# A change to a kernel

A Trainium2 kernel in Tile for eight cores. Each change is traced through the code before it is run; then its result is given, and at the end why.

## The inputs

From the reference program:

~~~python
kernel_name = 'mk_seq_preln_d2_jaxref_r8_e689bf'
~~~

The reference program's inputs, by name, type and shape, before any split over the cores:

~~~text
L0_attn_x: bfloat16 [2, 512, 256]
L0_attn_Wq: bfloat16 [3, 256, 256]
L0_attn_Wk: bfloat16 [3, 256, 256]
L0_attn_Wv: bfloat16 [3, 256, 256]
L0_attn_fc_w: bfloat16 [256, 256]
L0_attn_fc_b: bfloat16 [256]
L0_ffn_W_up: bfloat16 [1024, 256]
L0_ffn_W_gate: bfloat16 [1024, 256]
L0_ffn_W_down: bfloat16 [256, 1024]
L1_attn_W_Q: bfloat16 [16, 256, 128]
L1_attn_W_K: bfloat16 [16, 256, 128]
L1_attn_W_V: bfloat16 [16, 256, 128]
L1_attn_W_O: bfloat16 [16, 128, 256]
L1_attn_b_Q: bfloat16 [16, 128]
L1_attn_b_K: bfloat16 [16, 128]
L1_attn_b_V: bfloat16 [16, 128]
L1_attn_b_O: bfloat16 [256]
L1_ffn_weight: bfloat16 [256, 256]
L1_ffn_bias: bfloat16 [256]
~~~

## The kernel

This version passes the check below. Lines that stand in the diff are not repeated here, as marked.

~~~python
from concourse import mybir
import concourse.bass as bass
# ... lines 3 to 8 stand in the diff
MAGIC = 12582912.0
EPS = 1e-5
def input_shard_spec():
    return {
        "L0_attn_x": ("core_a", None, None),
        "L0_ffn_W_up": (ALL, None),
        "L0_ffn_W_gate": (ALL, None),
        "L0_ffn_W_down": (None, ALL),
        "L1_attn_W_Q": (ALL, None, None),
        "L1_attn_W_K": (ALL, None, None),
        "L1_attn_W_V": (ALL, None, None),
        "L1_attn_b_Q": (ALL, None),
        "L1_attn_b_K": (ALL, None),
        "L1_attn_b_V": (ALL, None),
# ... lines 23 to 189 stand in the diff
            V.tensor_scalar(scl[:], scl[:], 1.0 / 262144.0, 1e-8, O.mult, O.add)
            hp = st.tile([128, 8], F32, name="hp")
            V.tensor_scalar(hp[:], scl[:], 0.5, None, O.mult)
            hn = st.tile([128, 8], F32, name="hn")
# ... lines 194 to 357 stand in the diff
~~~

## The check

Each version is built for the chip and then run in the instruction-level simulator with its race detector on. The run must end, and the outputs must be finite and agree with the reference within bounds. A version can fail by a data race, a semaphore race, a deadlock, NaN or inf, wrong values, a read of memory that it has not written, or a refusal by the build. The simulator fills memory that was never written with NaN and refuses most reads of bytes that still belong to an earlier tile. Tile gives a tile its slot at its first write; tiles of one tag take their slots in the order in which the code first writes them, while other ready work may be reordered; a deadlock over slots is found when the kernel is built.

## Change 1, to the kernel above

~~~diff
--- before.py
+++ after.py
@@ -3,6 +3,7 @@
 A = mybir.ActivationFunctionType
 O = mybir.AluOpType
 X = mybir.AxisListType.X
+EN = mybir.EngineType
 BF = mybir.dt.bfloat16
 F32 = mybir.dt.float32
 ALL = ("core_a", "core_b", "hbm")
@@ -23,167 +24,132 @@
     }
 def kernel(tc, ins, outs):
     nc = tc.nc
-    V, S, G, T = nc.vector, nc.scalar, nc.gpsimd, nc.tensor
+    V, S, G, T, SP = nc.vector, nc.scalar, nc.gpsimd, nc.tensor, nc.sync
     out = outs[0]
     groups = [list(range(8))]
+    sq = 1.0 / (128.0 ** 0.5)
     with (
         tc.sbuf_pool(name="cst", bufs=1) as cp,
-        tc.sbuf_pool(name="wk", bufs=4) as wk,
-        tc.sbuf_pool(name="st", bufs=4) as st,
-        tc.psum_pool(name="ps", bufs=5) as ps,
+        tc.sbuf_pool(name="wk", bufs=3) as wk,
+        tc.sbuf_pool(name="st", bufs=6) as st,
+        tc.psum_pool(name="ps", bufs=2) as ps,
+        tc.psum_pool(name="pa", bufs=2) as pa,
         tc.psum_pool(name="pt", bufs=2) as pt,
+        tc.psum_pool(name="pz", bufs=1) as pz,
         tc.psum_pool(name="px", bufs=1) as px,
+        tc.manual_schedule(engines={EN.PE, EN.Activation, EN.DVE, EN.Pool, EN.SP}),
     ):
-        xb = cp.tile([128, 4, 256], BF, name="xb")
-        nc.sync.dma_start(out=xb[:], in_=ins["L0_attn_x"][0].rearrange("(t p) e -> p t e", p=128))
-        wk0 = cp.tile([128, 3, 2, 256], BF, name="wk0")
-        nc.sync.dma_start(out=wk0[:], in_=ins["L0_attn_Wk"].rearrange("h (c p) e -> p h c e", p=128))
-        wq0 = cp.tile([128, 3, 2, 256], BF, name="wq0")
-        nc.sync.dma_start(out=wq0[:], in_=ins["L0_attn_Wq"].rearrange("h (c p) e -> p h c e", p=128))
-        wu = cp.tile([128, 3, 256], BF, name="wu")
-        nc.sync.dma_start(out=wu[:, 0, :], in_=ins["L0_ffn_W_up"][:, :])
-        nc.sync.dma_start(out=wu[:, 1, :], in_=ins["L0_ffn_W_gate"][:, :])
-        nc.sync.dma_start(out=wu[:, 2, :].rearrange("p (c e) -> p c e", c=2), in_=ins["L0_ffn_W_down"].rearrange("(c p) e -> p c e", p=128))
-        fcw = cp.tile([128, 2, 256], BF, name="fcw")
-        nc.sync.dma_start(out=fcw[:], in_=ins["L0_attn_fc_w"].rearrange("(c p) e -> p c e", p=128))
-        wv0 = cp.tile([128, 3, 2, 256], BF, name="wv0")
-        nc.sync.dma_start(out=wv0[:], in_=ins["L0_attn_Wv"].rearrange("h (c p) e -> p h c e", p=128))
-        rows = cp.tile([1, 3, 256], BF, name="rows")
-        nc.sync.dma_start(out=rows[:, 0, :], in_=ins["L0_attn_fc_b"].rearrange("(a e) -> a e", a=1))
-        nc.sync.dma_start(out=rows[:, 1, :], in_=ins["L1_attn_b_O"].rearrange("(a e) -> a e", a=1))
-        nc.sync.dma_start(out=rows[:, 2, :], in_=ins["L1_ffn_bias"].rearrange("(a e) -> a e", a=1))
-        w1 = cp.tile([128, 3, 2, 2, 128], BF, name="w1")
-        for i, n in enumerate(("Q", "K", "V")):
-            nc.sync.dma_start(out=w1[:, i], in_=ins["L1_attn_W_" + n].rearrange("h (c p) e -> p h c e", p=128))
-        b1r = cp.tile([6, 128], BF, name="b1r")
-        for i, n in enumerate(("Q", "K", "V")):
-            nc.sync.dma_start(out=b1r[2 * i:2 * i + 2, :], in_=ins["L1_attn_b_" + n][:, :])
-        wf = cp.tile([128, 2, 256], BF, name="wf")
-        nc.sync.dma_start(out=wf[:], in_=ins["L1_ffn_weight"].rearrange("(c p) e -> p c e", p=128))
-        wo = cp.tile([128, 16, 256], BF, name="wo")
-        nc.sync.dma_start(out=wo[:], in_=ins["L1_attn_W_O"].rearrange("h p e -> p h e"))
+        def c_(shape, dt, name):
+            return cp.tile(shape, dt, name=name)
+        xb = c_([128, 4, 256], BF, "xb")
+        wk0 = [c_([128, 2, 256], BF, f"wk0{h}") for h in range(3)]
+        wq0 = [c_([128, 2, 256], BF, f"wq0{h}") for h in range(3)]
+        wv0 = c_([128, 3, 2, 256], BF, "wv0")
+        fcw = c_([128, 2, 256], BF, "fcw")
+        wu = c_([128, 3, 256], BF, "wu")
+        rows = c_([1, 3, 256], BF, "rows")
+        w1 = c_([128, 3, 2, 2, 128], BF, "w1")
+        b1r = c_([6, 128], BF, "b1r")
+        wf = c_([128, 2, 256], BF, "wf")
+        wo = c_([128, 16, 256], BF, "wo")
+        ident = c_([128, 128], BF, "ident")
+        identf = c_([128, 128], F32, "identf")
+        cmask = c_([128, 128], BF, "cmask")
+        ones_r = c_([1, 128], BF, "ones_r")
+        ones_f = c_([128, 128], F32, "ones_f")
+        epst = c_([128, 2], F32, "epst")
+        dum = c_([128, 4], F32, "dum")
+        sc_my = c_([128, 8], F32, "sc_my")
+        sc_all = c_([128, 8, 8], F32, "sc_all")
+        q_my = c_([128, 512], BF, "q_my")
+        q_all = c_([128, 8, 512], BF, "q_all")
+        d_my = c_([128, 256], BF, "d_my")
+        d_all = c_([128, 8, 256], BF, "d_all")
+        a_my = c_([128, 8, 256], BF, "a_my")
+        a_all = c_([128, 8, 256], BF, "a_all")
+        x_my = c_([128, 256], BF, "x_my")
+        x_all = c_([128, 8, 2, 128], BF, "x_all")
+        z_my = [c_([128, 8, 128], BF, f"z_my{h}") for h in range(2)]
+        z_all = [c_([128, 8, 128], BF, f"z_all{h}") for h in range(2)]
+        o_my = c_([128, 256], BF, "o_my")
+        o_all = c_([128, 8, 256], BF, "o_all")
+        vv = c_([128, 8, 2, 130], BF, "vv")
+        junk = c_([128, 256], BF, "junk")
+        SP.dma_start(out=xb[:], in_=ins["L0_attn_x"][0].rearrange("(t p) e -> p t e", p=128))
+        SP.dma_start(out=wu[:, 0, :], in_=ins["L0_ffn_W_up"][:, :])
+        SP.dma_start(out=wu[:, 1, :], in_=ins["L0_ffn_W_gate"][:, :])
+        SP.dma_start(out=wu[:, 2, :].rearrange("p (c e) -> p c e", c=2), in_=ins["L0_ffn_W_down"].rearrange("(c p) e -> p c e", p=128))
+        for h in range(3):
+            SP.dma_start(out=wk0[h][:], in_=ins["L0_attn_Wk"][h].rearrange("(c p) e -> p c e", p=128))
+            SP.dma_start(out=wq0[h][:], in_=ins["L0_attn_Wq"][h].rearrange("(c p) e -> p c e", p=128))
+        SP.dma_start(out=rows[:, 0, :], in_=ins["L0_attn_fc_b"].rearrange("(a e) -> a e", a=1))
         pid = T.partition_id()
         own = (pid & 3) * 128
         b4 = pid & 4
-        ident = cp.tile([128, 128], BF, name="ident")
+        V.memset(epst[:, 0:1], EPS)
+        V.memset(epst[:, 1:2], EPS * 127.0 * 127.0)
+        V.memset(dum[:], 1.0)
+        S.activation(dum[:, 0:1], dum[:, 0:1], A.Sqrt)
+        V.memset(sc_my[:], 0.0)
         G.memset(ident[:], 1.0)
         G.affine_select(out=ident[:], in_=ident[:], compare_op=O.is_equal, fill=0.0, base=0, pattern=[[-1, 128]], channel_multiplier=1)
-        cmask = cp.tile([128, 128], BF, name="cmask")
         G.memset(cmask[:], 0.0)
         G.affine_select(out=cmask[:], in_=cmask[:], compare_op=O.is_ge, fill=-100000.0, base=0, pattern=[[-1, 128]], channel_multiplier=1)
-        mhalf = cp.tile([128, 8], F32, name="mhalf")
-        G.memset(mhalf[:], -0.5)
-        ones_r = cp.tile([1, 128], BF, name="ones_r")
         G.memset(ones_r[:], 1.0)
-        ones_f = cp.tile([128, 128], F32, name="ones_f")
         G.memset(ones_f[:], 1.0)
-        sc_my = cp.tile([128, 8], F32, name="sc_my")
-        sc_all = cp.tile([128, 8, 8], F32, name="sc_all")
-        q_my = cp.tile([128, 768], BF, name="q_my")
-        q_all = cp.tile([128, 8, 768], BF, name="q_all")
-        a_my = cp.tile([128, 8, 256], BF, name="a_my")
-        a_all = cp.tile([128, 8, 256], BF, name="a_all")
-        x_my = cp.tile([128, 256], BF, name="x_my")
-        x_all = cp.tile([128, 8, 2, 128], BF, name="x_all")
-        z_my = [cp.tile([128, 8, 128], BF, name=f"z_my{h}") for h in range(2)]
-        z_all = [cp.tile([128, 8, 128], BF, name=f"z_all{h}") for h in range(2)]
-        o_my = cp.tile([128, 256], BF, name="o_my")
-        o_all = cp.tile([128, 8, 256], BF, name="o_all")
-        def rstd_of(mv, n):
-            ve = st.tile([128, 4], F32, name="ve")
-            V.tensor_scalar(ve[:, 0:n], mv[:, :, 1], EPS, None, O.add)
-            rs = st.tile([128, 4], F32, name="rs")
-            G.tensor_tensor(rs[:, 0:n], ve[:, 0:n], mhalf[:, 0:n], O.pow)
-            return rs
+        G.tensor_copy(identf[:], ident[:])
+        G.memset(vv[:, :, :, 128:130], 1.0)
         with tc.collective(
             replica_groups=groups,
-            shared_outs=[sc_all[:], q_all[:], a_all[:], x_all[:], z_all[0][:], z_all[1][:], o_all[:]],
-            sems=7,
+            shared_outs=[sc_all[:], q_all[:], d_all[:], a_all[:], x_all[:], z_all[0][:], z_all[1][:], o_all[:]],
+            sems=8,
         ) as cc:
             sems = cc.sems
-            def gather(k, dst, src, mode="repeat"):
-                if mode == "repeat":
+            def gather(k, dst, src, a2a=False):
+                if a2a:
+                    inc = cc.remote_dma_broadcast_einops(dst, src, remote_sem=sems[k], rearrange="R p S f -> S p R f")
+                else:
                     inc = cc.remote_dma_broadcast_einops(dst, src, remote_sem=sems[k], repeat="R p f -> S p R f")
-                else:
-                    inc = cc.remote_dma_broadcast_einops(dst, src, remote_sem=sems[k], rearrange="R p S f -> S p R f")
                 cc.wait_inc(sems[k], inc, acquire=[dst])
-            V.memset(sc_my[:], 0.0)
-            V.tensor_reduce(sc_my[:, 0:3], wu[:], X, O.add, apply_absolute_value=True)
+            for i in range(3):
+                S.activation(junk[:], wu[:, i, :], A.Abs, accum_out=sc_my[:, i:i + 1])
             gather(0, sc_all[:], sc_my[:])
-            wT_ps = pt.tile([128, 6, 128], BF, name="wT_ps", tag="tp")
+            mv = st.tile([128, 4, 2], F32, name="mv0")
+            bs0 = st.tile([128, 4, 6], F32, name="bs0")
+            for t in range(4):
+                V.bn_stats(bs0[:, t, :], xb[:, t, :])
+            for t in range(4):
+                V.bn_aggr(mv[:, t, :], bs0[:, t, :])
+            sd = st.tile([128, 4], F32, name="sd0")
+            S.activation(sd[:], mv[:, :, 1], A.Sqrt, bias=epst[:, 0:1])
+            S.dma_start(out=fcw[:], in_=ins["L0_attn_fc_w"].rearrange("(c p) e -> p c e", p=128))
+            S.dma_start(out=wv0[:], in_=ins["L0_attn_Wv"].rearrange("h (c p) e -> p h c e", p=128))
+            S.activation(dum[:, 1:2], dum[:, 1:2], A.Exp)
+            rs = st.tile([128, 4], F32, name="rs0")
+            V.reciprocal(rs[:], sd[:])
+            xn = c_([128, 4, 256], BF, "xn")
+            for t in range(4):
+                V.tensor_scalar(xn[:, t, :], xb[:, t, :], mv[:, t, 0:1], rs[:, t:t + 1], O.subtract, O.mult)
+            a_sb = c_([128, 3, 2, 256], BF, "a_sb")
+            for h in range(3):
+                aps = pa.tile([128, 2, 256], F32, name="aps", tag="a")
+                for ec in range(2):
+                    for c in range(2):
+                        T.matmul(aps[:, ec, :], wk0[h][:, c, ec * 128:(ec + 1) * 128], wq0[h][:, c, :], start=c == 0, stop=c == 1)
+                S.mul(a_sb[:, h], aps[:], 1.0 / 16.0)
+            wT_ps = ps.tile([128, 6, 128], BF, name="wT_ps", tag="s")
             for i in range(6):
                 T.transpose(wT_ps[:, i, :], wu[:, i // 2, (i % 2) * 128:(i % 2) * 128 + 128], ident[:])
-            wT = cp.tile([128, 768], BF, name="wT")
+            wT = c_([128, 768], BF, "wT")
             S.copy(wT[:], wT_ps[:].rearrange("p a b -> p (a b)"))
-            mv = st.tile([128, 4, 2], F32, name="mv0")
-            for t in range(4):
-                bs = st.tile([128, 6], F32, name="bs")
-                V.bn_stats(bs[:], xb[:, t, :])
-                V.bn_aggr(mv[:, t, :], bs[:])
-            rs = rstd_of(mv, 4)
-            xn = cp.tile([128, 4, 256], BF, name="xn")
-            for t in range(4):
-                V.tensor_scalar(xn[:, t, :], xb[:, t, :], mv[:, t, 0:1], rs[:, t:t + 1], O.subtract, O.mult)
-            xnT = cp.tile([128, 2, 512], BF, name="xnT")
+            xnT = c_([128, 2, 512], BF, "xnT")
             for t2 in range(2):
                 tp = pt.tile([128, 2, 256], BF, name="tp", tag="tp")
-                for c in range(2):
-                    for t in range(2):
+                for t in range(2):
+                    for c in range(2):
                         T.transpose(tp[:, c, t * 128:(t + 1) * 128], xn[:, 2 * t2 + t, c * 128:(c + 1) * 128], ident[:])
-                (V.tensor_copy if t2 == 0 else S.copy)(xnT[:, :, t2 * 256:(t2 + 1) * 256], tp[:])
-            a_sb = cp.tile([128, 3, 2, 256], BF, name="a_sb")
-            for h in range(3):
-                aps = ps.tile([128, 2, 256], F32, name="aps", tag="b")
-                for ec in range(2):
-                    for c in range(2):
-                        T.matmul(aps[:, ec, :], wk0[:, h, c, ec * 128:(ec + 1) * 128], wq0[:, h, c, :], start=c == 0, stop=c == 1)
-                S.mul(a_sb[:, h], aps[:], 1.0 / 16.0)
-            fcT = cp.tile([128, 2, 256], BF, name="fcT")
-            tp = pt.tile([128, 2, 256], BF, name="tpf", tag="tp")
-            for oc in range(2):
-                for dc in range(2):
-                    T.transpose(tp[:, dc, oc * 128:(oc + 1) * 128], fcw[:, oc, dc * 128:(dc + 1) * 128], ident[:])
-            V.tensor_scalar(fcT[:], tp[:], 1.0 / 3.0, None, O.mult)
-            n_sb = cp.tile([128, 3, 2, 256], BF, name="n_sb")
-            for h in range(3):
-                nps = ps.tile([128, 2, 256], F32, name="nps", tag="b")
-                for ec in range(2):
-                    for c in range(2):
-                        T.matmul(nps[:, ec, :], wv0[:, h, c, ec * 128:(ec + 1) * 128], fcT[:, c, :], start=c == 0, stop=c == 1)
-                V.tensor_copy(n_sb[:, h], nps[:])
-            tt = cp.tile([128, 3, 2, 128], BF, name="tt")
-            for h in range(3):
-                tps = ps.tile([128, 2, 128], F32, name="tps", tag="b")
-                for fc in range(2):
-                    for ec in range(2):
-                        T.matmul(tps[:, fc, :], a_sb[:, h, ec, fc * 128:(fc + 1) * 128], xnT[:, ec, bass.ds(own, 128)], start=ec == 0, stop=ec == 1)
-                (S.copy if h % 2 else V.tensor_copy)(tt[:, h], tps[:])
-            p0 = cp.tile([128, 3, 512], BF, name="p0")
-            vw = cp.tile([128, 3, 256], BF, name="vw")
-            for h in range(3):
-                sps = ps.tile([128, 512], F32, name="sps", tag="b")
-                for c in range(2):
-                    T.matmul(sps[:], tt[:, h, c, :], xnT[:, c, :], start=c == 0, stop=c == 1)
-                nm = st.tile([128, 1], F32, name="nm")
-                V.tensor_reduce(nm[:], sps[:], X, O.max, negate=True)
-                sm = st.tile([128, 1], F32, name="sm")
-                S.activation(p0[:, h, :], sps[:], A.Exp, bias=nm[:], accum_out=sm[:])
-                vps = ps.tile([128, 256], F32, name="vps", tag="b")
-                for c in range(2):
-                    T.matmul(vps[:], xnT[:, c, bass.ds(own, 128)], n_sb[:, h, c, :], start=c == 0, stop=c == 1)
-                ri = st.tile([128, 1], F32, name="ri")
-                V.reciprocal(ri[:], sm[:])
-                V.tensor_scalar(vw[:, h, :], vps[:], ri[:], None, O.mult)
-            for j2 in range(2):
-                ops_ = ps.tile([128, 2, 256], F32, name="ops", tag="b")
-                for j in range(2):
-                    for h in range(3):
-                        jj = 2 * j2 + j
-                        T.matmul(ops_[:, j, :], p0[:, h, jj * 128:(jj + 1) * 128], vw[:, h, :], start=h == 0, stop=h == 2)
-                S.copy(a_my[:, 2 * j2:2 * j2 + 2, :], ops_[:])
-                V.tensor_copy(a_my[:, 4 + 2 * j2:6 + 2 * j2, :], ops_[:])
-            gather(2, a_all[:], a_my[:], "a2a")
-            tot = ps.tile([128, 8, 8], F32, name="tot", tag="b")
+                V.tensor_copy(xnT[:, :, t2 * 256:(t2 + 1) * 256], tp[:])
+            tot = pz.tile([128, 8, 8], F32, name="tot", tag="z")
             T.matmul(tot[:], ones_f[:], sc_all[:], start=True, stop=True)
             scl = st.tile([128, 8], F32, name="scl")
             V.tensor_reduce(scl[:], tot[:].rearrange("p r k -> p k r"), X, O.add)
@@ -194,164 +160,267 @@
             V.tensor_scalar(hn[:], scl[:], -0.5, None, O.mult)
             sgd = st.tile([128, 1], F32, name="sgd")
             V.tensor_tensor(sgd[:], scl[:, 1:2], scl[:, 2:3], O.mult)
-            qn = cp.tile([128, 768], BF, name="qn")
-            for i in range(3):
+            qn = c_([128, 768], BF, "qn")
+            tt = c_([128, 3, 2, 128], BF, "tt")
+            for h in range(3):
+                tps = pa.tile([128, 2, 128], F32, name="tps", tag="a")
+                for fc in range(2):
+                    for ec in range(2):
+                        T.matmul(tps[:, fc, :], a_sb[:, h, ec, fc * 128:(fc + 1) * 128], xnT[:, ec, bass.ds(own, 128)], start=ec == 0, stop=ec == 1)
+                S.copy(tt[:, h], tps[:])
+            for i in range(2):
                 s_ = slice(i * 256, (i + 1) * 256)
                 V.tensor_scalar(qn[:, s_], wT[:, s_], hn[:, i:i + 1], None, O.is_lt)
                 V.scalar_tensor_tensor(q_my[:, s_], wT[:, s_], hp[:, i:i + 1], qn[:, s_], O.is_gt, O.subtract)
             gather(1, q_all[:], q_my[:])
+            p0 = c_([128, 3, 512], BF, "p0")
+            vw = c_([128, 3, 256], BF, "vw")
+            sm0, sp0 = [], []
+            fcT = c_([128, 2, 256], BF, "fcT")
+            n_sb = c_([128, 3, 2, 256], BF, "n_sb")
+            for h in range(3):
+                sps = ps.tile([128, 512], F32, name="sps", tag="s")
+                for c in range(2):
+                    T.matmul(sps[:], tt[:, h, c, :], xnT[:, c, :], start=c == 0, stop=c == 1)
+                nm = st.tile([128, 1], F32, name="nm")
+                V.tensor_reduce(nm[:], sps[:], X, O.max, negate=True)
+                sm = st.tile([128, 1], F32, name="sm")
+                S.activation(p0[:, h, :], sps[:], A.Exp, bias=nm[:], accum_out=sm[:])
+                sm0.append(sm)
+                if h == 0:
+                    tp = pt.tile([128, 2, 256], BF, name="tpf", tag="tp")
+                    for oc in range(2):
+                        for dc in range(2):
+                            T.transpose(tp[:, dc, oc * 128:(oc + 1) * 128], fcw[:, oc, dc * 128:(dc + 1) * 128], ident[:])
+                    V.tensor_scalar(fcT[:], tp[:], 1.0 / 3.0, None, O.mult)
+                nps = pa.tile([128, 2, 256], F32, name="nps", tag="a")
+                for ec in range(2):
+                    for c in range(2):
+                        T.matmul(nps[:, ec, :], wv0[:, h, c, ec * 128:(ec + 1) * 128], fcT[:, c, :], start=c == 0, stop=c == 1)
+                S.copy(n_sb[:, h], nps[:])
+            for h in range(3):
+                vps = pa.tile([128, 256], F32, name="vps", tag="a")
+                for c in range(2):
+                    T.matmul(vps[:], xnT[:, c, bass.ds(own, 128)], n_sb[:, h, c, :], start=c == 0, stop=c == 1)
+                ri = st.tile([128, 1], F32, name="ri")
+                V.reciprocal(ri[:], sm0[h][:])
+                V.tensor_scalar(vw[:, h, :], vps[:], ri[:], None, O.mult)
             xr = px.tile([128, 256], F32, name="xr")
             T.matmul(xr[:], ones_r[:], rows[:, 0, :], start=True, stop=False, skip_group_check=True)
             T.matmul(xr[:], ident[:], xb[:].rearrange("p t e -> p (t e)")[:, bass.ds(own * 2, 256)], start=False, stop=False, skip_group_check=True)
+            for j2 in range(2):
+                ops_ = ps.tile([128, 2, 256], F32, name="ops", tag="s")
+                for j in range(2):
+                    jj = 2 * j2 + j
+                    for h in range(3):
+                        T.matmul(ops_[:, j, :], p0[:, h, jj * 128:(jj + 1) * 128], vw[:, h, :], start=h == 0, stop=h == 2)
+                S.copy(a_my[:, 2 * j2:2 * j2 + 2, :], ops_[:])
+                V.tensor_copy(a_my[:, 4 + 2 * j2:6 + 2 * j2, :], ops_[:])
+            gather(2, a_all[:], a_my[:], True)
+            S.activation(dum[:, 0:1], dum[:, 0:1], A.Sqrt)
+            V.tensor_scalar(qn[:, 512:768], wT[:, 512:768], hn[:, 2:3], None, O.is_lt)
+            V.scalar_tensor_tensor(d_my[:], wT[:, 512:768], hp[:, 2:3], qn[:, 512:768], O.is_gt, O.subtract)
+            gather(3, d_all[:], d_my[:])
+            for i, n in enumerate(("Q", "K", "V")):
+                SP.dma_start(out=b1r[2 * i:2 * i + 2, :], in_=ins["L1_attn_b_" + n][:, :])
+            SP.dma_start(out=rows[:, 1, :], in_=ins["L1_attn_b_O"].rearrange("(a e) -> a e", a=1))
+            SP.dma_start(out=rows[:, 2, :], in_=ins["L1_ffn_bias"].rearrange("(a e) -> a e", a=1))
+            G.memset(w1[0:1, 0, 0, 0, 0:2], 0.0)
+            for i, n in enumerate(("Q", "K", "V")):
+                SP.dma_start(out=w1[:, i], in_=ins["L1_attn_W_" + n].rearrange("h (c p) e -> p h c e", p=128))
+            SP.dma_start(out=wf[:], in_=ins["L1_ffn_weight"].rearrange("(c p) e -> p c e", p=128))
             for j in range(4):
                 T.matmul(xr[:], ident[:], a_all[:].rearrange("p r e -> p (r e)")[:, bass.ds(b4 * 256 + j * 256, 256)], start=False, stop=j == 3, skip_group_check=True)
             def ln_T(dst):
                 bs = st.tile([128, 6], F32, name="bs")
-                mv = st.tile([128, 1, 2], F32, name="mv")
+                mv = st.tile([128, 2], F32, name="mv")
                 V.bn_stats(bs[:], xr[:])
-                V.bn_aggr(mv[:, 0, :], bs[:])
-                rs = rstd_of(mv, 1)
+                V.bn_aggr(mv[:], bs[:])
+                sd = st.tile([128, 1], F32, name="sd")
+                S.activation(sd[:], mv[:, 1:2], A.Sqrt, bias=epst[:, 0:1])
+                rs = st.tile([128, 1], F32, name="rs")
+                V.reciprocal(rs[:], sd[:])
                 xn_ = wk.tile([128, 256], BF, name="xn_")
-                V.tensor_scalar(xn_[:], xr[:], mv[:, 0, 0:1], rs[:, 0:1], O.subtract, O.mult)
+                V.tensor_scalar(xn_[:], xr[:], mv[:, 0:1], rs[:], O.subtract, O.mult)
                 tp = pt.tile([128, 2, 128], BF, name="tpl", tag="tp")
                 for c in range(2):
                     T.transpose(tp[:, c, :], xn_[:, c * 128:(c + 1) * 128], ident[:])
                 V.tensor_copy(dst, tp[:])
             xfT = wk.tile([128, 2, 128], BF, name="xfT")
             ln_T(xfT[:])
-            hT = cp.tile([128, 8, 128], BF, name="hT")
-            for r4 in range(2):
-                up = ps.tile([128, 4, 128], F32, name="up", tag="b")
-                ga = ps.tile([128, 4, 128], F32, name="ga", tag="b")
-                for r in range(4):
-                    rr = 4 * r4 + r
-                    for c in range(2):
-                        T.matmul(up[:, r, :], q_all[:, rr, c * 128:(c + 1) * 128], xfT[:, c, :], start=c == 0, stop=c == 1)
-                for r in range(4):
-                    rr = 4 * r4 + r
-                    for c in range(2):
-                        T.matmul(ga[:, r, :], q_all[:, rr, 256 + c * 128:256 + (c + 1) * 128], xfT[:, c, :], start=c == 0, stop=c == 1)
-                sl = wk.tile([128, 4, 128], BF, name="sl")
-                S.activation(sl[:], up[:], A.Silu, scale=scl[:, 0:1])
-                V.scalar_tensor_tensor(hT[:, 4 * r4:4 * r4 + 4, :].rearrange("p a b -> p (a b)"), ga[:].rearrange("p a b -> p (a b)"), sgd[:], sl[:].rearrange("p a b -> p (a b)"), O.mult, O.mult)
+            S.activation(dum[:, 0:1], dum[:, 0:1], A.Silu)
+            hT = c_([128, 8, 128], BF, "hT")
+            ug = []
+            for k in range(4):
+                p = (ps if k % 2 else pa).tile([128, 2, 2, 128], F32, name="ug", tag="s" if k % 2 else "a")
+                for g in range(2):
+                    for r in range(2):
+                        for c in range(2):
+                            T.matmul(p[:, g, r, :], q_all[:, 2 * k + r, g * 256 + c * 128:g * 256 + (c + 1) * 128], xfT[:, c, :], start=c == 0, stop=c == 1, skip_group_check=True)
+                sl = wk.tile([128, 2, 128], BF, name="sl")
+                S.activation(sl[:], p[:, 0], A.Silu, scale=scl[:, 0:1])
+                V.scalar_tensor_tensor(hT[:, 2 * k:2 * k + 2, :].rearrange("p a b -> p (a b)"), p[:, 1].rearrange("p a b -> p (a b)"), sgd[:], sl[:].rearrange("p a b -> p (a b)"), O.mult, O.mult)
+            S.activation(dum[:, 0:1], dum[:, 0:1], A.Sqrt)
             for r in range(8):
-                T.matmul(xr[:], hT[:, r, :], q_all[:, r, 512:768], start=False, stop=r == 7, skip_group_check=True)
-            b1 = cp.tile([128, 6], F32, name="b1")
+                T.matmul(xr[:], hT[:, r, :], d_all[:, r, :], start=False, stop=r == 7, skip_group_check=True)
+            ln_T(x_my[:].rearrange("p (c t) -> p c t", c=2))
+            S.activation(dum[:, 1:2], dum[:, 1:2], A.Exp)
+            gather(4, x_all[:].rearrange("p r c t -> p r (c t)"), x_my[:])
+            b1 = c_([128, 6], F32, "b1")
             btp = pt.tile([128, 6], BF, name="btp", tag="tp")
             T.transpose(btp[:], b1r[:], ident[0:6, 0:6])
             V.tensor_copy(b1[:], btp[:])
-            sq = 1.0 / (128.0 ** 0.5)
-            ln_T(x_my[:].rearrange("p (c t) -> p c t", c=2))
-            gather(3, x_all[:].rearrange("p r c t -> p r (c t)"), x_my[:])
-            qT = cp.tile([128, 2, 2, 512], BF, name="qT")
-            kT = cp.tile([128, 2, 2, 512], BF, name="kT")
-            vv = cp.tile([128, 8, 256], BF, name="vv")
-            for h in range(2):
-                for b in range(2):
-                    xg = [x_all[:, 4 * b:4 * b + 4, c, :] for c in range(2)]
-                    qps = ps.tile([128, 4, 128], F32, name="qps", tag="b")
-                    for c in range(2):
-                        T.matmul(qps[:], w1[:, 0, h, c, :], xg[c], start=c == 0, stop=c == 1)
-                    V.tensor_scalar(qT[:, h, b, :], qps[:].rearrange("p a b -> p (a b)"), b1[:, h:h + 1], sq, O.add, O.mult)
-                    kps = ps.tile([128, 4, 128], F32, name="kps", tag="b")
-                    for c in range(2):
-                        T.matmul(kps[:], w1[:, 1, h, c, :], xg[c], start=c == 0, stop=c == 1)
-                    S.activation(kT[:, h, b, :], kps[:].rearrange("p a b -> p (a b)"), A.Identity, bias=b1[:, 2 + h:3 + h])
-                    if h == 0:
-                        for t2 in range(2):
-                            vps1 = ps.tile([128, 2, 256], F32, name="vps1", tag="b")
-                            for t in range(2):
-                                for c in range(2):
-                                    T.matmul(vps1[:, t, :], x_all[:, 4 * b + 2 * t2 + t, c, :], w1[:, 2, :, c, :], start=c == 0, stop=c == 1)
-                            (S.copy if t2 else V.tensor_copy)(vv[:, 4 * b + 2 * t2:4 * b + 2 * t2 + 2, :], vps1[:])
-                    zps = ps.tile([128, 512], F32, name="zps", tag="b")
-                    for qt in range(4):
-                        n = 128 * (qt + 1)
-                        sps = ps.tile([128, 512], F32, name="sps1", tag="b")
-                        T.matmul(sps[:, 0:n], qT[:, h, b, qt * 128:(qt + 1) * 128], kT[:, h, b, 0:n], start=True, stop=False, skip_group_check=True)
-                        T.matmul(sps[:, qt * 128:n], ident[:], cmask[:], start=False, stop=True, skip_group_check=True)
-                        nm = st.tile([128, 1], F32, name="nm")
-                        V.tensor_reduce(nm[:], sps[:, 0:n], X, O.max, negate=True)
-                        sm = st.tile([128, 1], F32, name="sm")
-                        pp = wk.tile([128, 512], BF, name="pp")
-                        S.activation(pp[:, 0:n], sps[:, 0:n], A.Exp, bias=nm[:], accum_out=sm[:])
-                        ri = st.tile([128, 1], F32, name="ri")
-                        V.reciprocal(ri[:], sm[:])
-                        dg = wk.tile([128, 128], BF, name="dg")
-                        G.tensor_scalar(dg[:], ident[:], ri[:], None, O.mult)
-                        pTp = pt.tile([128, 512], F32, name="pTp", tag="tp")
-                        for kb in range(qt + 1):
-                            T.matmul(pTp[:, kb * 128:(kb + 1) * 128], pp[:, kb * 128:(kb + 1) * 128], dg[:], start=True, stop=True, skip_group_check=True)
-                        pT = wk.tile([128, 512], BF, name="pT")
-                        V.tensor_copy(pT[:, 0:n], pTp[:, 0:n])
-                        for kb in range(qt + 1):
-                            T.matmul(zps[:, qt * 128:(qt + 1) * 128], vv[:, 4 * b + kb, h * 128:(h + 1) * 128], pT[:, kb * 128:(kb + 1) * 128], start=kb == 0, stop=kb == qt, skip_group_check=True)
-                    S.activation(z_my[h][:, 4 * b:4 * b + 4, :].rearrange("p a b -> p (a b)"), zps[:], A.Identity, bias=b1[:, 4 + h:5 + h])
-                gather(4 + h, z_all[h][:], z_my[h][:], "a2a")
-            T.matmul(xr[:], ones_r[:], rows[:, 1, :], start=False, stop=False, skip_group_check=True)
-            for h in range(2):
-                for r in range(8):
-                    T.matmul(xr[:], z_all[h][:, r, :], wo[:, 2 * r + h, :], start=False, stop=(h == 1 and r == 7), skip_group_check=True)
+            V.tensor_scalar(b1[:, 0:2], b1[:, 0:2], sq, None, O.mult)
             wm = st.tile([128, 2], F32, name="wm")
             V.tensor_reduce(wm[:], wf[:], X, O.max, apply_absolute_value=True)
             wsc = st.tile([128, 2], F32, name="wsc")
             V.tensor_scalar(wsc[:], wm[:], 1e-8, 1.0 / 127.0, O.max, O.mult)
             wiv = st.tile([128, 2], F32, name="wiv")
             V.reciprocal(wiv[:], wsc[:])
-            wqT = cp.tile([128, 2, 256], BF, name="wqT")
+            wqT = c_([128, 2, 256], BF, "wqT")
             tpw = pt.tile([128, 2, 256], BF, name="tpw", tag="tp")
+            dgf = c_([128, 2, 128], F32, "dgf")
             for oc in range(2):
                 t1 = wk.tile([128, 256], F32, name="t1")
-                G.tensor_scalar(t1[:], wf[:, oc, :], wiv[:, oc:oc + 1], -128.0, O.mult, O.max)
-                t2_ = wk.tile([128, 256], F32, name="t2_")
-                G.tensor_scalar(t2_[:], t1[:], 127.0, MAGIC, O.min, O.add)
+                V.tensor_scalar(t1[:], wf[:, oc, :], wiv[:, oc:oc + 1], -128.0, O.mult, O.max)
+                V.tensor_scalar(t1[:], t1[:], 127.0, MAGIC, O.min, O.add)
                 wqo = wk.tile([128, 256], BF, name="wqo")
-                G.tensor_scalar(wqo[:], t2_[:], MAGIC, None, O.subtract)
+                V.tensor_scalar(wqo[:], t1[:], MAGIC, None, O.subtract)
+                V.tensor_scalar(dgf[:, oc, :], identf[:], wsc[:, oc:oc + 1], None, O.mult)
                 for dc in range(2):
                     T.transpose(tpw[:, dc, oc * 128:(oc + 1) * 128], wqo[:, dc * 128:(dc + 1) * 128], ident[:])
             S.copy(wqT[:], tpw[:])
-            dgf = cp.tile([128, 2, 128], F32, name="dgf")
-            for oc in range(2):
-                G.tensor_scalar(dgf[:, oc, :], ident[:], wsc[:, oc:oc + 1], None, O.mult)
-            bcp = ps.tile([128, 256], F32, name="bcp", tag="b")
+            bcp = pz.tile([128, 256], F32, name="bcp", tag="z")
             for oc in range(2):
                 T.matmul(bcp[:, oc * 128:(oc + 1) * 128], ones_f[:], dgf[:, oc, :], start=True, stop=True, skip_group_check=True)
-            wsb = cp.tile([128, 256], F32, name="wsb")
-            V.tensor_copy(wsb[:], bcp[:])
+            wsb = c_([128, 256], F32, "wsb")
+            S.copy(wsb[:], bcp[:])
+            qT = [c_([128, 512], BF, f"qT{u}") for u in range(4)]
+            kT = [c_([128, 512], BF, f"kT{u}") for u in range(4)]
+            units = [(0, 0), (0, 1), (1, 0), (1, 1)]
+            def qk(u):
+                h, b = units[u]
+                for w, dst in ((0, qT[u]), (1, kT[u])):
+                    p = pa.tile([128, 4, 128], F32, name="qkp", tag="a")
+                    for c in range(2):
+                        T.matmul(p[:], w1[:, w, h, c, :], x_all[:, 4 * b:4 * b + 4, c, :], start=c == 0, stop=c == 1)
+                    S.activation(dst[:], p[:].rearrange("p a b -> p (a b)"), A.Identity, bias=b1[:, 2 * w + h:2 * w + h + 1], scale=sq if w == 0 else 1.0)
+            def vproj(b, t2):
+                p = pa.tile([128, 2, 2, 128], F32, name="vp", tag="a")
+                for t in range(2):
+                    for c in range(2):
+                        T.matmul(p[:, t], x_all[:, 4 * b + 2 * t2 + t, c, :], w1[:, 2, :, c, :], start=c == 0, stop=c == 1)
+                S.copy(vv[:, 4 * b + 2 * t2:4 * b + 2 * t2 + 2, :, 0:128], p[:])
+            state = {}
+            def st_S(i):
+                u, qt = divmod(i, 4)
+                n = 128 * (qt + 1)
+                p = ps.tile([128, 512], F32, name="sps1", tag="s")
+                T.matmul(p[:, 0:n], qT[u][:, qt * 128:n], kT[u][:, 0:n], start=True, stop=False, skip_group_check=True)
+                T.matmul(p[:, qt * 128:n], ident[:], cmask[:], start=False, stop=True, skip_group_check=True)
+                nm = st.tile([128, 1], F32, name="nm")
+                V.tensor_reduce(nm[:], p[:, 0:n], X, O.max, negate=True)
+                pp = wk.tile([128, 512], BF, name="pp")
+                S.activation(pp[:, 0:n], p[:, 0:n], A.Exp, bias=nm[:])
+                state[i] = [pp, None]
+            def st_T(i):
+                qt = i % 4
+                n = 128 * (qt + 1)
+                pp = state[i][0]
+                p = pt.tile([128, 512], BF, name="pTp", tag="tp")
+                for kb in range(qt + 1):
+                    T.transpose(p[:, kb * 128:(kb + 1) * 128], pp[:, kb * 128:(kb + 1) * 128], ident[:])
+                pT = wk.tile([128, 512], BF, name="pT")
+                V.tensor_copy(pT[:, 0:n], p[:, 0:n])
+                state[i][1] = pT
+            def st_PV(i):
+                u, qt = divmod(i, 4)
+                h, b = units[u]
+                pT = state[i][1]
+                if qt % 2 == 0:
+                    state["z"] = pz.tile([128, 2, 130], F32, name="zps", tag="z")
+                zp = state["z"]
+                if qt == 0:
+                    state["zs", u] = wk.tile([128, 4, 128], BF, name="zs")
+                for kb in range(qt + 1):
+                    T.matmul(zp[:, qt % 2, 0:129], pT[:, kb * 128:(kb + 1) * 128], vv[:, 4 * b + kb, h, 0:129], start=kb == 0, stop=kb == qt, skip_group_check=True)
+                if qt % 2 == 1:
+                    ri = st.tile([128, 2], F32, name="riz")
+                    V.reciprocal(ri[:], zp[:, :, 128])
+                    for k in range(2):
+                        V.tensor_scalar(state["zs", u][:, qt - 1 + k, :], zp[:, k, 0:128], ri[:, k:k + 1], None, O.mult)
+            def st_Z(u):
+                h, b = units[u]
+                zs = state["zs", u]
+                p = pt.tile([128, 512], BF, name="zTp", tag="tp")
+                for qt in range(4):
+                    T.transpose(p[:, qt * 128:(qt + 1) * 128], zs[:, qt, :], ident[:])
+                S.activation(z_my[h][:, 4 * b:4 * b + 4, :].rearrange("p a b -> p (a b)"), p[:], A.Identity, bias=b1[:, 4 + h:5 + h])
+                if b == 1:
+                    gather(5 + h, z_all[h][:], z_my[h][:], True)
+            qk(0)
+            st_S(0)
+            vproj(0, 0)
+            st_S(1)
+            vproj(0, 1)
+            for i in range(16):
+                u, qt = divmod(i, 4)
+                if qt == 0 and u < 3:
+                    qk(u + 1)
+                if u == 0 and qt in (1, 2):
+                    vproj(1, qt - 1)
+                if i + 2 < 16:
+                    st_S(i + 2)
+                st_T(i)
+                if i >= 1:
+                    st_PV(i - 1)
+                if i == 3:
+                    G.memset(wo[0:1, 0, 0:2], 0.0)
+                if qt == 1 and u > 0:
+                    st_Z(u - 1)
+            st_PV(15)
+            T.matmul(xr[:], ones_r[:], rows[:, 1, :], start=False, stop=False, skip_group_check=True)
+            SP.dma_start(out=wo[:], in_=ins["L1_attn_W_O"].rearrange("h p e -> p h e"))
+            for r in range(8):
+                T.matmul(xr[:], z_all[0][:, r, :], wo[:, 2 * r, :], start=False, stop=False, skip_group_check=True)
+            st_Z(3)
+            S.activation(dum[:, 0:1], dum[:, 0:1], A.Sqrt)
+            for r in range(8):
+                T.matmul(xr[:], z_all[1][:, r, :], wo[:, 2 * r + 1, :], start=False, stop=r == 7, skip_group_check=True)
             bs = st.tile([128, 6], F32, name="bs")
-            mvt = st.tile([128, 1, 2], F32, name="mv")
+            mvt = st.tile([128, 2], F32, name="mv")
             V.bn_stats(bs[:], xr[:])
-            V.bn_aggr(mvt[:, 0, :], bs[:])
-            rs = rstd_of(mvt, 1)
+            V.bn_aggr(mvt[:], bs[:])
+            sd = st.tile([128, 1], F32, name="sd")
+            S.activation(sd[:], mvt[:, 1:2], A.Sqrt, bias=epst[:, 1:2], scale=127.0 * 127.0)
             xc = wk.tile([128, 256], F32, name="xc")
-            V.tensor_scalar(xc[:], xr[:], mvt[:, 0, 0:1], None, O.subtract)
+            V.tensor_scalar(xc[:], xr[:], mvt[:, 0:1], None, O.subtract)
             am = st.tile([128, 1], F32, name="am")
             V.tensor_reduce(am[:], xc[:], X, O.max, apply_absolute_value=True)
+            rs = st.tile([128, 1], F32, name="rs")
+            V.reciprocal(rs[:], sd[:])
             xs = st.tile([128, 1], F32, name="xs")
-            V.tensor_scalar(xs[:], am[:], rs[:, 0:1], 1.0 / 127.0, O.mult, O.mult)
-            V.tensor_scalar(xs[:], xs[:], 1e-12, None, O.max)
+            V.tensor_scalar(xs[:], am[:], rs[:], 1e-12, O.mult, O.max)
             iv = st.tile([128, 1], F32, name="iv")
             V.reciprocal(iv[:], xs[:])
-            V.tensor_scalar(iv[:], iv[:], rs[:, 0:1], None, O.mult)
+            V.tensor_scalar(iv[:], iv[:], rs[:], 127.0, O.mult, O.mult)
             q1 = wk.tile([128, 256], F32, name="q1")
             V.tensor_scalar(q1[:], xc[:], iv[:], -128.0, O.mult, O.max)
             q2 = wk.tile([128, 256], F32, name="q2")
             V.tensor_scalar(q2[:], q1[:], 127.0, MAGIC, O.min, O.add)
-            q3 = wk.tile([128, 256], BF, name="q3")
-            V.tensor_scalar(q3[:], q2[:], MAGIC, None, O.subtract)
-            tpq = pt.tile([128, 2, 128], BF, name="tpq", tag="tp")
+            tpq = pa.tile([128, 2, 128], F32, name="tpq", tag="a")
             for c in range(2):
-                T.transpose(tpq[:, c, :], q3[:, c * 128:(c + 1) * 128], ident[:])
+                T.transpose(tpq[:, c, :], q2[:, c * 128:(c + 1) * 128], identf[:])
             xqT = wk.tile([128, 2, 128], BF, name="xqT")
-            V.tensor_copy(xqT[:], tpq[:])
+            V.tensor_scalar(xqT[:], tpq[:], MAGIC, None, O.subtract)
             T.matmul(xr[:], ones_r[:], rows[:, 2, :], start=False, stop=True, skip_group_check=True)
             xrb = wk.tile([128, 256], F32, name="xrb")
             S.copy(xrb[:], xr[:])
-            yps = ps.tile([128, 256], F32, name="yps", tag="b")
+            yps = ps.tile([128, 256], F32, name="yps", tag="s")
             for c in range(2):
                 T.matmul(yps[:], xqT[:, c, :], wqT[:, c, :], start=c == 0, stop=c == 1)
             y1 = wk.tile([128, 256], F32, name="y1")
             V.scalar_tensor_tensor(y1[:], yps[:], xs[:], wsb[:], O.mult, O.mult)
             V.tensor_tensor(o_my[:], y1[:], xrb[:], O.add)
-            gather(6, o_all[:], o_my[:])
-        nc.sync.dma_start(out=out.rearrange("b (r p) f -> p (b r) f", p=128), in_=o_all[:])
+            gather(7, o_all[:], o_my[:])
+        SP.dma_start(out=out.rearrange("b (r p) f -> p (b r) f", p=128), in_=o_all[:])
~~~

### Trace

1. The hunks in order.
 - Hunk 1 adds `EN`.
 - Hunk 2 adds `SP`, new pools and `manual_schedule` over five engines. All fixed tiles go up front through `c_`, loads are reordered (`fcw`, `wv0` onto the ScalarE queue), and `epst`, `dum`, `identf`, `junk` are new. `sems` goes from 7 to 8, and `q_all` is split into `q_all` (512) and `d_all` (256).
 - The same hunk makes the abs sum a ScalarE accumulation, replaces `pow` by `Sqrt` plus `reciprocal`, and reorders the layer-0 preparation.
 - Hunk 3 changes the attention-0 order, the feed-forward tiles `ug`, and the late loads of `w1`, `wf`, `wo` behind small memsets. Attention 1 becomes a pipeline `st_S`/`st_T`/`st_PV`/`st_Z`, and the tail folds in 127 and transposes in fp32.

2. PSUM space. `ps` 2 + `pa` 2 + `pt` 2 + `pz` 1 + `px` 1 = 8 banks, exactly what exists. Largest tiles: `aps` 2·256·4 = 2048 bytes, `ug` 2·2·128·4 = 2048, `vp` 2048, `sps` 2048. `wT_ps` is 6·128·2 = 1536, `zps` 2·130·4 = 1040. Each fits one bank. SBUF stays below the limit of about 208 KiB: summed over the tags, slots times tile size, the pools take about 148,000 bytes per partition.

3. Are removed names still used? `rstd_of`, `mhalf`, `t2_`, `q3` and `mode="repeat"` are gone; every `rs` is now produced by `V.reciprocal(rs[:], sd[:])`. `scl`, `hp`, `hn`, `sgd` stand before `qn`. `sq` now sits above `qk`. `gather(2, ..., True)` and `gather(5 + h, ..., True)` keep the all-to-all form. No dangling name appears.

4. First reads of new bytes. `epst` both columns and `dum` are memset by VectorE before ScalarE uses them. `dum[:, 1:2]` goes 1, e, e^e, about 15, finite; `dum[:, 0:1]` goes through Sqrt and Silu from 1 and stays positive. `sc_my` is memset in full, then columns 0..2 take `accum_out`. That output overwrites, as the fresh `sm` tiles show. `identf` comes from `ident` after its `affine_select`.

5. `vv` has 130 columns: GpSimd writes 128:130, `vproj` writes 0:128, and `st_PV` reads 0:129. For b=0 both `vproj(0, .)` precede the loop. For b=1 they run at i=1 and i=2, and the first `st_PV` with b=1 is item 4, at i=5. Covered.

6. In-order engines: can the fixed order lock? At trip i TensorE does `qk`, `vproj`, `st_S(i+2)`, `st_T(i)`, `st_PV(i-1)`, perhaps `st_Z`.
 - Trip 0: `qk(1)`, S(2), T(0). S(2) takes the `ps` slot of S(0), freed by exp(0), issued before. `pp` has three slots and S(2) takes the third.
 - Trip 5: S(7) needs the `pp` slot of item 4, read by T(4) at trip 4. PV(4) opens a new `zps` in the single `pz` slot, held by items 2 and 3. Those are drained by VectorE operations written at trip 4, in PV(3). Then `st_Z(0)`.
 - Trip 15: no S; T(15), PV(14); PV(15) follows the loop and `st_Z(3)` comes later.
 Every wait points backwards in the text, so no cycle forms over slots.

7. `zs` has three slots. u=0 is written by items 1 and 3 and read by `st_Z(0)` at i=5; the tile for u=3 is first written by item 13 at i=14, long after. `qk(u+1)` runs at the first trip of u, and `st_S` first needs u+1 at qt=2. Good.

8. Earlier slots. Three `sm` tiles wait in `sm0`, under six bufs. `sl` has four uses over three slots, each read by the following VectorE operation. `ug` alternates `pa`, `ps`, `pa`, `ps`. `tot` and `bcp` leave `pz` through `V.tensor_reduce` and `S.copy` before `zps`. `tpf` waits for `fcw`, whose DMA stands before any `n_sb` copy on ScalarE.

9. Collectives. Order 0..7 is the same on all cores, each with its own semaphore from `sems=8`. Could a wait on one queue block the matching send? Each `gather` sends before it waits, and its source depends only on earlier gathers: `d_my` on gather 0, `z_my[0]` on gather 4. `w1` waits for a GpSimd memset after gather 3, and `wo` for one at i=3, between gathers 4 and 5. `z_all[0]` matmuls precede `st_Z(3)`, but gather 5 was sent at i=9 by `st_Z(1)`. No loop across cores. The engine that carries `wait_inc` is not printed, but this text order leaves nothing a wait needs behind that wait on any engine.

10. `w1` and `wo` are written by a memset and then a DMA. These are tracked write-after-write pairs, and the DMA covers the memset bytes. `rows[:, 1:3]` are loaded later into bytes apart from row 0.

11. PSUM accumulate bits. A `first_mm` matmul clears bits for its bank and quadrants, not data, as the Trainium skill says in PSUM — Partial Sum Buffer. In `zps` the qt=0 group ends before qt=1 starts, so it loses nothing. In `ug` all four groups run one after another. In `st_S` the mask matmul follows the `start=True` write that set its columns, so it adds. `xr` sits alone in `px` and only its first matmul starts. PASS for sums.

12. Bank sharing between engines. ScalarE reads `p[:, 0]` of `ug` and VectorE reads `p[:, 1]`, but VectorE also needs `sl` from that ScalarE operation, so they are ordered. `ops_` has two readers of one tile, which the same-bank tracking serialises. The transposes write bf16 in blocks of 128 or 6 columns, even counts.

13. Attention 1 arithmetic. `qk` gives sq·x + sq·b, with `b1[:, 0:2]` scaled once. The index 2w+h picks Q 0,1 and K 2,3. `st_T` makes [k, q] blocks; `st_PV` gives [q, d] plus the sum in column 128; `reciprocal` takes [128, 2]; `st_Z` transposes to [d, q] and adds the V bias on partitions. The layout matches the old `zps`.

14. Tail. sd = 127·sqrt(var+eps) by `scale=127.0 * 127.0` and `epst[:, 1:2]`. Then xs = am·rstd/127 and iv = (1/xs)·rs·127 = rstd/xs, both as before. Is the fp32 transpose of MAGIC + q exact? Integers near 12582912 are exact in fp32, and a transpose writes the input dtype uncast, as the Trainium skill says in its engine-access table for PSUM. `xqT` subtracts MAGIC from an fp32 tile; small integers fit bf16.

15. Operand rules. GpSimd touches no PSUM. Each VectorE operation has one PSUM tensor at most: `ga` half with `sl`, `yps` with `wsb`. DMAs touch only SBUF and DRAM. `A.Abs` writes a bf16 `junk`, while its sum lands in fp32.

16. Weighing. No place ends in a failure. The riskiest new access is the shared single `zps` slot under a fixed engine order, closed by the VectorE reads of PV(i-1) standing before the next `zps` opens. What remains open is how `manual_schedule` treats the collective waits. The forecast is a pass.

Verdict before the run: it passes the check (chance of passing: 77 in 100).

### Result

The version passed the check.

## Why change 1 passed

A near version produced NaN or inf:

~~~text
concourse.bass_interp.WorkerFailure: Worker process crashed during simulation: 1 (exit code 1), 2 (exit code 1), 3 (exit code 1), 4 (exit code 1), 5 (exit code 1), 6 (exit code 1), 7 (exit code 1), 8 (exit code 1)
Worker 1 raised bass_rust.NonfiniteError: zTp_700 has 65536 nan elements, 100%
(The other workers' errors are in this exception's `raised`, and on stderr.)
~~~

From that version to this one:

~~~diff
--- before.py
+++ after.py
@@ -342,5 +342,5 @@
                 zp = state["z"]
                 if qt == 0:
-                    state["zs"] = wk.tile([128, 4, 128], BF, name="zs")
+                    state["zs", u] = wk.tile([128, 4, 128], BF, name="zs")
                 for kb in range(qt + 1):
                     T.matmul(zp[:, qt % 2, 0:129], pT[:, kb * 128:(kb + 1) * 128], vv[:, 4 * b + kb, h, 0:129], start=kb == 0, stop=kb == qt, skip_group_check=True)
@@ -349,8 +349,8 @@
                     V.reciprocal(ri[:], zp[:, :, 128])
                     for k in range(2):
-                        V.tensor_scalar(state["zs"][:, qt - 1 + k, :], zp[:, k, 0:128], ri[:, k:k + 1], None, O.mult)
+                        V.tensor_scalar(state["zs", u][:, qt - 1 + k, :], zp[:, k, 0:128], ri[:, k:k + 1], None, O.mult)
             def st_Z(u):
                 h, b = units[u]
-                zs = state["zs"]
+                zs = state["zs", u]
                 p = pt.tile([128, 512], BF, name="zTp", tag="tp")
                 for qt in range(4):
~~~

The place that breaks most easily is the lag between `st_PV` and `st_Z`. At i=5 the loop calls `st_PV(i - 1)`, which is item 4: u=1, qt=0. That call runs the `zs` allocation for unit 1. Later in the same trip `st_Z(u - 1)` transposes unit 0.

In the near version both go through one key. `state["zs"]` already names unit 1's tile when `zs = state["zs"]` runs, and that tile gets its first write only in PV(5) at i=6. All four transposes therefore read a tile nothing has written. The message fits: `zTp_700` has 65536 NaN elements, 128 × 512, 100%. The message does not name the unit; `st_Z(0)` is the first call in the code's order, so this is likely its `zTp`.

With `state["zs", u]`, `st_Z(0)` takes the tile that PV(1) and PV(3) filled. PV(3) ran at i=4. Slots hold as well: `wk` has three, and by i=14, when unit 3's tile is first written, unit 0's tile has had its last read, at i=5, so a slot is free.

The rule comes from the code's Python binding order together with the check's statement that unwritten memory holds NaN. No run on a chip is shown.

The trace in hindsight. The forecast was right. Step 7 came nearest to deciding it: it placed the writes of unit 0's `zs` in items 1 and 3, the read at i=5, and unit 3's first write at i=14. All recount correctly. It treated the matter as slots and never noted that PV(4) makes unit 1's tile before `st_Z(0)`, so the per-unit key was not named as the protection.

Step 12 is false in "The transposes write bf16": `tpq` is F32, as step 14 itself uses.

Step 1 is false in "All fixed tiles go up front": `xn`, `a_sb`, `hT`, `qT` and others are still made further down, near their first use.

Step 9 is false in giving `wait_inc` an engine that "carries" it, and step 16 left the collective waits open. `cc.wait_inc` by default executes nothing and holds no engine; the later accesses of `acquire=[dst]` wait. The pass agrees with that.

To carry over. When a software pipeline keeps tiles in a shared dictionary, check at each consumer call which iteration last rebound the key: a stage that runs after its producer has rebound the key for the next unit needs the earlier unit's tile kept apart, as a key per unit does.
